# A change to a kernel

A Trainium2 kernel in Tile. Each change is traced through the code before it is run; then its result is given, and at the end why.

## The inputs

From the reference program:

~~~python
kernel_name = 'mk_gnn_ffn_d2_gnn_r32_13c8d6'
~~~

The reference program's inputs, by name, type and shape:

~~~text
x: float32 [3125, 256]
src: int32 [53125]
dst: int32 [53125]
edge_attr_16: float32 [53125, 16]
L0_gnn_mW1: float32 [528, 512]
L0_gnn_mb1: float32 [512]
L0_gnn_mW2: float32 [512, 256]
L0_gnn_mb2: float32 [256]
L0_gnn_uW1: float32 [512, 512]
L0_gnn_ub1: float32 [512]
L0_gnn_uW2: float32 [512, 256]
L0_gnn_ub2: float32 [256]
L0_ffn_sW1: float32 [256, 256]
L0_ffn_sb1: float32 [256]
L0_ffn_sW2: float32 [256, 128]
L0_ffn_sb2: float32 [128]
L0_ffn_sW3: float32 [128, 256]
L0_ffn_sb3: float32 [256]
L0_ffn_eW1: float32 [4, 256, 128]
L0_ffn_eb1: float32 [4, 128]
L0_ffn_eW2: float32 [4, 128, 64]
L0_ffn_eb2: float32 [4, 64]
L0_ffn_eW3: float32 [4, 64, 256]
L0_ffn_eb3: float32 [4, 256]
L0_ffn_gW: float32 [256, 4]
L0_ffn_gb: float32 [4]
L1_gnn_W_l1: float32 [256, 256]
L1_gnn_b1: float32 [256]
L1_gnn_W_r1: float32 [256, 256]
L1_gnn_W_l2: float32 [256, 256]
L1_gnn_b2: float32 [256]
L1_gnn_W_r2: float32 [256, 256]
L1_ffn_attention_mask: float32 [8, 1, 1, 128]
L1_ffn_wr: float32 [256, 1]
L1_ffn_br: float32 [1]
L1_ffn_w1: float32 [256, 1024]
L1_ffn_b1: float32 [1024]
L1_ffn_w2: float32 [1024, 256]
L1_ffn_b2: float32 [256]
~~~

## The kernel

This version passes the check below. Parts that the changes do not touch are left out, as marked.

~~~python
from contextlib import ExitStack
import concourse.bass as bass
import concourse.tile as tile
from concourse import mybir
from concourse.masks import make_identity
from concourse._compat import with_exitstack
F32 = mybir.dt.float32
F16 = mybir.dt.float16
I32 = mybir.dt.int32
AF = mybir.ActivationFunctionType
OP = mybir.AluOpType
AX = mybir.AxisListType
P = 128
N, E, D, HID = 3125, 53125, 256, 512
NB = -(-N // P)
NP = NB * P
TAIL = N - (NB - 1) * P
ET = -(-E // P)
ETAIL = E - (ET - 1) * P
GB = 4
GROUPS = [(k, min(GB, NB - k)) for k in range(0, NB, GB)]
UB = 2
PAIRS = [(k, min(UB, NB - k)) for k in range(0, NB, UB)]
EPS = 1e-5
HW = HID + 1
NE = 4
KEEP = max(1, N // 2) - 1
WIN = 48
BN, NBK = 32, -(-N // 32)
CAP, ROUNDS = 640, 5
FULL = 3
RW = HID + 3
# ... lines 33 to 35 left out
NCH = 8
def window(t):
    q, i = divmod(t, 2)
    return min(max(15 * q + q // 16 - 20 + 7 * i, 0), NP - WIN)
@with_exitstack
def gnn_ffn_kernel(ctx: ExitStack, tc: tile.TileContext, a: dict, out: bass.AP):
    nc = tc.nc
    assert ET % GB == 0
    const = ctx.enter_context(tc.tile_pool(name="const", bufs=1))
    dram = ctx.enter_context(tc.tile_pool(name="dram", bufs=1, space=bass.MemoryType.DRAM))
    rings = []
    def ring(stack, bufs=8):
        rings.append(stack.enter_context(tc.tile_pool(name="psum", bufs=bufs, space=bass.MemoryType.PSUM)))
    small = ctx.enter_context(tc.tile_pool(name="small", bufs=3))
    work = ctx.enter_context(tc.tile_pool(name="work", bufs=3))
    def bank(name):
        return rings[-1].tile([P, 512], F32, tag="bank", name=name)
    x = const.tile([P, NB, D], F32, name="x")
# ... lines 54 to 57 left out
    ident = const.tile([P, P], F32, name="ident")
    make_identity(nc, ident)
    cols = const.tile([P, P], F32, name="cols")
    nc.gpsimd.iota(cols, pattern=[[1, P]], base=0, channel_multiplier=0, allow_small_or_imprecise_dtypes=True)
    rowid = const.tile([P, 1], F32, name="rowid")
    nc.gpsimd.iota(rowid, pattern=[[0, 1]], base=0, channel_multiplier=1, allow_small_or_imprecise_dtypes=True)
    before = const.tile([P, P], F32, name="before")
    nc.vector.tensor_scalar(before, cols, rowid, None, op0=OP.is_lt)
    eps = const.tile([P, 1], F32, name="eps")
    nc.vector.memset(eps, EPS)
    def load(pool, name, shape, src, eng=None):
        t = pool.tile(shape, F32, name=name)
        (eng or nc.sync).dma_start(t, src)
        return t
    def weight(pool, name, w):
        k, m = w.shape
        if k <= P:
            return load(pool, name, [k, 1, m], w.rearrange("(o k) m -> k o m", o=1))
        return load(pool, name, [P, k // P, m], w.rearrange("(k p) m -> p k m", p=P))
    def row_bias(pool, name, b, n):
        return load(pool, name, [P, n], bass.AP(tensor=b.tensor, offset=b.offset, ap=[[0, P], [1, n]]))
    def col_bias(pool, name, b, n):
        q = min(n, P)
        return load(pool, name, [q, n // q], b.rearrange("(m q) -> q m", q=q))
    def copy(dst, src):
        nc.scalar.activation(dst, src, AF.Copy)
    def layernorm_rows(k0, nb, add_to_x):
        mv = small.tile([P, GB, 2], F32, name="mv")
        for i in range(nb):
            st = small.tile([P, 6], F32, name="st")
            nc.vector.bn_stats(st, x[:, k0 + i, :])
            nc.vector.bn_aggr(mv[:, i, :], st)
        rstd = small.tile([P, GB], F32, name="rstd")
# ... lines 91 to 93 left out
        for i in range(nb):
            xn = work.tile([P, D], F32, name="xn", bufs=4)
            nc.vector.tensor_scalar(xn, x[:, k0 + i, :], mv[:, i, 0:1], rstd[:, i:i + 1],
                                    op0=OP.subtract, op1=OP.mult)
            if add_to_x:
                nc.gpsimd.tensor_tensor(out=x[:, k0 + i, :], in0=x[:, k0 + i, :], in1=xn, op=OP.add)
            xns.append(xn)
        return xns
    def layernorm_turn(xns, xT):
        for i, xn in enumerate(xns):
            pt = bank("pt")
            for c in range(2):
                nc.tensor.transpose(pt[:, c * P:(c + 1) * P], xn[:, c * P:(c + 1) * P], ident)
            copy(xT[:, :, i * P:(i + 1) * P], pt[:, :D].rearrange("p (c n) -> p c n", c=2))
    def layernorm(k0, nb, xT, add_to_x):
        layernorm_turn(layernorm_rows(k0, nb, add_to_x), xT)
    tab_a = dram.tile([NP, HID], F32, name="tab_a")
    tab_b = dram.tile([NP, HID], F32, name="tab_b")
    hsum = dram.tile([NP + P, HW], F32, name="hsum")
    K0 = H0 // P
    adj = dram.tile([NB * NP + P, P], F32, name="adj")
    half0 = adj[:K0 * NP, :].rearrange("(s b) c -> s (b c)", b=K0)
    half1 = adj[K0 * NP:NB * NP, :].rearrange("(s b) c -> s (b c)", b=NB - K0)
    cbuf = dram.tile([NBK * CAP + ET * P, RW], F32, name="cbuf")
    dflat = dram.tile([ET, P], F32, name="dflat")
    zres = dram.tile([NP, 2 * D], F32, name="zres")
    xT0 = dram.tile([P, 2, NP], F32, name="xT0")
# ... lines 121 to 123 left out
    wl0 = l0.enter_context(tc.tile_pool(name="wl0", bufs=1))
    le = ExitStack()
    ep = le.enter_context(tc.tile_pool(name="edge", bufs=1))
    def edge_ends(pool):
        for name in ("src", "dst"):
            t = pool.tile([P, ET], I32, name=name)
            nc.vector.memset(t[:, ET - 1:ET], NBK * BN if name == "src" else N - 1)
            nc.sync.dma_start(t[:, :ET - 1], a[name + "_main"])
            nc.sync.dma_start(t[:ETAIL, ET - 1:ET], a[name + "_tail"])
            yield t
    src, dst = edge_ends(ep)
    empty = ep.tile([P, 2 * RW], F32, name="empty")
    nc.vector.memset(empty, 0.0)
    def clear(b0, nb, r0):
        per = (CAP - r0 * P) // P
        to = bass.AP(tensor=cbuf.tensor, offset=cbuf.offset + (b0 * CAP + r0 * P) * RW,
                     ap=[[per * RW, P], [CAP * RW, nb], [1, per * RW]])
        for i in range(0, per, 2):
            n = min(2, per - i) * RW
            nc.scalar.dma_start(bass.AP(tensor=to.tensor, offset=to.offset + i * RW,
                                        ap=[[per * RW, P], [CAP * RW, nb], [1, n]]),
                                empty[:, :n].unsqueeze(1).to_broadcast([P, nb, n]))
    for b0 in range(0, NBK - 1, 16):
        clear(b0, min(16, NBK - 1 - b0), FULL)
    clear(NBK - 1, 1, FULL - 1)
    with tc.tile_pool(name="tab", bufs=2) as tp:
        mw1 = weight(tp, "mw1", a["L0_gnn_mW1"][0:2 * D])
        mb1 = row_bias(tp, "mb1", a["L0_gnn_mb1"], HID)
        for k0, nb in GROUPS:
            xT = tp.tile([P, 2, GB * P], F32, name="xTa")
            layernorm(k0, nb, xT, True)
            nc.sync.dma_start(xT0[:, :, k0 * P:(k0 + nb) * P], xT[:, :, :nb * P])
            for k in range(k0, k0 + nb):
                at = slice((k - k0) * P, (k - k0 + 1) * P)
                for h, tab in enumerate((tab_a, tab_b)):
# ... lines 159 to 162 left out
                    t = tp.tile([P, HID], F32, name=f"t{h}", bufs=3)
                    if h == 0:
                        nc.vector.tensor_tensor(t, pp, mb1, op=OP.add)
                    else:
                        copy(t, pp)
                    nc.sync.dma_start(tab[k * P:(k + 1) * P, :], t)
    mw2 = weight(wl0, "mw2", a["L0_gnn_mW2"])
    mb2 = load(wl0, "mb2", [1, D], a["L0_gnn_mb2"].rearrange("(o m) -> o m", o=1))
    uw1 = weight(wl0, "uw1", a["L0_gnn_uW1"])
    ub1 = col_bias(wl0, "ub1", a["L0_gnn_ub1"], HID)
    uw2 = weight(wl0, "uw2", a["L0_gnn_uW2"])
    ub2 = row_bias(wl0, "ub2", a["L0_gnn_ub2"], D)
# ... lines 175 to 180 left out
    ew1 = wl0.tile([P, NE, 2, 128], F32, name="ew1")
    ew2 = wl0.tile([P, NE, 64], F32, name="ew2")
    ew3 = wl0.tile([65, NE, D], F32, name="ew3")
# ... lines 184 to 190 left out
    gw = weight(wl0, "gw", a["L0_ffn_gW"])
    gbias = row_bias(wl0, "gbias", a["L0_ffn_gb"], NE)
    lr1 = wl0.tile([P, 2, 2 * D], F32, name="lr1")
    for j, w in enumerate("lr"):
        nc.sync.dma_start(lr1[:, :, j * D:(j + 1) * D], a[f"L1_gnn_W_{w}1"].rearrange("(k p) m -> p k m", p=P))
    b1 = row_bias(wl0, "b1", a["L1_gnn_b1"], D)
    placing, prep = ExitStack(), ExitStack()
    pl = placing.enter_context(tc.tile_pool(name="placing", bufs=1))
    tmp = prep.enter_context(tc.tile_pool(name="prep", bufs=1))
    wrel = tmp.tile([P, ET], F32, name="wrel")
    nc.gpsimd.iota(wrel[:].rearrange("p (a b i) -> p a b i", b=16, i=2), pattern=[[241, ET // 32], [15, 16], [7, 2]],
                   base=-20, channel_multiplier=0, allow_small_or_imprecise_dtypes=True)
    nc.vector.tensor_scalar(wrel, wrel, 0.0, float(NP - WIN), op0=OP.max, op1=OP.min)
    half = const.tile([P, 1], F32, name="half")
    nc.vector.tensor_scalar(half, rowid, 64.0, None, op0=OP.is_ge)
    inrow = const.tile([P, 1], F32, name="inrow")
    nc.vector.scalar_tensor_tensor(inrow, half, -64.0, rowid, op0=OP.mult, op1=OP.add)
    thr = pl.tile([P, ET // 2], F32, name="thr")
    pairs = wrel[:].rearrange("p (q i) -> p q i", i=2)
    nc.vector.tensor_tensor(thr, pairs[:, :, 1], pairs[:, :, 0], op=OP.subtract)
    nc.vector.scalar_tensor_tensor(thr, thr, half, pairs[:, :, 0], op0=OP.mult, op1=OP.add)
    nc.vector.tensor_scalar(thr, thr, inrow, None, op0=OP.add)
    d_f = tmp.tile([P, ET], F32, name="d_f")
    nc.vector.tensor_copy(d_f, dst)
    for t0 in range(0, ET, P):
        n = min(P, ET - t0)
        pt = bank("ptd")
        nc.tensor.transpose(pt[:n, :P], d_f[:, t0:t0 + n], ident)
        dT = tmp.tile([P, P], F32, name="dT", bufs=2)
        nc.vector.tensor_copy(dT[:n], pt[:n, :P])
        nc.sync.dma_start(dflat[t0:t0 + n, :], dT[:n])
    bad = pl.tile([P, 6], F32, name="bad")
    nc.vector.memset(bad, 0.0)
    nc.vector.tensor_tensor(wrel, d_f, wrel, op=OP.subtract)
    scr = tmp.tile([P, ET], F32, name="scr")
    nc.vector.tensor_scalar(scr, wrel, 0.0, None, op0=OP.is_lt, op1=OP.add, accum_out=bad[:, 0:1])
    nc.vector.tensor_scalar(scr, wrel, float(WIN - 1), None, op0=OP.is_gt, op1=OP.add, accum_out=bad[:, 1:2])
    field = pl.tile([P, ET, 3], F32, name="field")
    b_i = tmp.tile([P, ET], I32, name="b_i")
    nc.vector.tensor_scalar(b_i, src, BN.bit_length() - 1, None, op0=OP.logical_shift_right)
    bk = pl.tile([P, ET], F16, name="bk")
    nc.vector.tensor_copy(bk, b_i)
    base = pl.tile([P, ET], F32, name="base")
    past = pl.tile([P, ET], F32, name="past")
    nc.gpsimd.iota(past, pattern=[[P, ET]], base=NBK * CAP, channel_multiplier=1, allow_small_or_imprecise_dtypes=True)
    nc.vector.scalar_tensor_tensor(base, b_i, float(CAP), past, op0=OP.mult, op1=OP.subtract)
    nc.vector.tensor_scalar(b_i, src, BN - 1, None, op0=OP.bitwise_and)
    nc.vector.tensor_copy(scr, b_i)
    nc.vector.tensor_scalar(field[:, :, 0], scr, 1.0, None, op0=OP.add)
    hi = tmp.tile([P, ET], F32, name="hi")
# ... lines 241 to 244 left out
    over = tmp.tile([P, ET], F32, name="over")
    nc.vector.scalar_tensor_tensor(field[:, :, 1], scr, 4.0, hi, op0=OP.mult, op1=OP.add)
    nc.vector.tensor_scalar(over, d_f, float(H0), float(P - 4), op0=OP.is_ge, op1=OP.mult)
    nc.vector.scalar_tensor_tensor(field[:, :, 1], over, 1.0, field[:, :, 1], op0=OP.add, op1=OP.add)
    nc.vector.tensor_scalar(over, hi, -4.0, 0.0, op0=OP.add, op1=OP.max)
    nc.vector.scalar_tensor_tensor(over, over, float(W0 - W1), d_f, op0=OP.mult, op1=OP.add)
    nc.vector.scalar_tensor_tensor(over, hi, -float(W0), over, op0=OP.mult, op1=OP.add)
    nc.vector.tensor_scalar(field[:, :, 2], over, 1.0, None, op0=OP.add)
    later = const.tile([P, P], F16, name="later")
    nc.vector.tensor_scalar(later, cols, rowid, None, op0=OP.is_gt)
    ones = const.tile([P, P], F16, name="ones")
    nc.vector.memset(ones, 1.0)
    one = const.tile([P, 1], F32, name="one")
    nc.vector.memset(one, 1.0)
    ids = const.tile([P, 512], F16, name="ids")
    nc.gpsimd.iota(ids, pattern=[[1, 512]], base=0, channel_multiplier=0, allow_small_or_imprecise_dtypes=True)
    prior = const.tile([P, NE, NE], F32, name="prior")
    nc.gpsimd.iota(prior, pattern=[[1, NE], [-1, NE]], base=0, channel_multiplier=0, allow_small_or_imprecise_dtypes=True)
    nc.vector.tensor_scalar(prior, prior, 0.0, None, op0=OP.is_gt)
    nodes = const.tile([P, BN], F32, name="nodes")
    nc.vector.tensor_scalar(nodes, cols[:, :BN], 1.0, None, op0=OP.add)
    prep.close()
    with tc.tile_pool(name="deal", bufs=3) as dp, tc.tile_pool(name="win", bufs=1) as wp:
        RB = 8
        wins = []
        for i in range(RB):
            t = wp.tile([P, HID], F32, name=f"win{i}")
            for h in (0, 64):
                nc.sync.dma_start(t[h + WIN:h + 64, :], a["L0_gnn_mW1"][2 * D:2 * D + 16])
            wins.append(t)
        run = dp.tile([P, NBK], F16, name="run", bufs=3)
        nc.vector.memset(run, 0.0)
        pos = {}
        def place(t0, run):
            oh = dp.tile([P, GB, NBK], F16, name="oh")
            nc.vector.tensor_tensor(oh, ids[:, :NBK].unsqueeze(1).to_broadcast([P, GB, NBK]),
                                    bk[:, t0:t0 + GB].unsqueeze(2).to_broadcast([P, GB, NBK]), op=OP.is_equal)
            pk = bank("pk")
            out = pk[:, :GB * NBK].rearrange("p (g b) -> p g b", g=GB)
            nc.tensor.matmul(out, lhsT=later, rhs=oh, start=True, stop=False)
            for i in range(1, GB):
                nc.tensor.matmul(out[:, i:, :], lhsT=ones, rhs=oh[:, i - 1:i, :].to_broadcast([P, GB - i, NBK]),
                                 start=False, stop=False)
            nc.tensor.matmul(out, lhsT=ones, rhs=run.unsqueeze(1).to_broadcast([P, GB, NBK]), start=False, stop=True)
            four = dp.tile([P, NBK], F16, name="four")
            with nc.allow_low_precision("whole numbers up to four"):
                nc.vector.tensor_reduce(four, oh[:].rearrange("p g b -> p b g"), axis=AX.X, op=OP.add)
            nxt = dp.tile([P, NBK], F16, name="run", bufs=3)
            nc.vector.tensor_tensor(nxt, run, four, op=OP.add)
            own = dp.tile([P, GB, NBK], F32, name="own")
            nc.vector.tensor_tensor(own, out, oh, op=OP.mult)
            rank = dp.tile([P, GB], F32, name="rankb")
            nc.vector.tensor_reduce(rank, own, axis=AX.X, op=OP.add)
            to = dp.tile([P, GB], I32, name="to", bufs=6)
            row = dp.tile([P, GB], F32, name="rowb")
            nc.vector.tensor_tensor(row, rank, base[:, t0:t0 + GB], op=OP.add)
            nc.vector.scalar_tensor_tensor(row, rank, float(CAP), row, op0=OP.is_lt, op1=OP.mult)
            nc.vector.tensor_tensor(to, row, past[:, t0:t0 + GB], op=OP.add)
            return to, nxt
        def shares(t0):
            np_ = NCH // 2
            dd = dp.tile([P, np_, P], F32, name="dd", bufs=2)
            lh = dp.tile([P, np_, P], F32, name="lh", bufs=3)
            for i, h in enumerate((0, 64)):
                nc.sync.dma_start(dd[h:h + WIN], bass.AP(tensor=dflat.tensor, offset=dflat.offset + (t0 + i) * P,
                                                         ap=[[0, WIN], [2 * P, np_], [1, P]]))
                ea = a["ea_t"]
                m = np_ - (t0 + NCH >= ET and i == 1)
                nc.sync.dma_start(lh[h + WIN:h + 64, :m], bass.AP(tensor=ea.tensor, offset=ea.offset + (t0 + i) * P,
                                                                  ap=[[E, 16], [2 * P, m], [1, P]]))
                if m < np_:
                    nc.sync.dma_start(lh[h + WIN:h + 64, m, :ETAIL], ea[:, (ET - 1) * P:])
            for h in (0, 64):
                q0 = t0 // 2
                nc.vector.tensor_tensor(lh[h:h + WIN], dd[h:h + WIN],
                                        thr[h:h + WIN, q0:q0 + np_].unsqueeze(2).to_broadcast([WIN, np_, P]),
                                        op=OP.is_equal)
            return lh
        lhs = {}
        dealt = []
        def edges_before(run):
            pk = bank("pk")
            nc.tensor.matmul(pk[:, :NBK], lhsT=ones, rhs=run, start=True, stop=True)
            return pk[:, :NBK - 1]
        chunks = range(ET // GB)
        cut0 = max(c for c in chunks if all(window(t) + WIN <= H0 for t in range(c * GB)))
        cut1 = min(c for c in chunks if all(window(t) >= H0 for t in range(c * GB, ET)))
        for c in range(-2, ET // GB):
            if c + 2 in (cut0, cut1):
                few = dp.tile([P, NBK - 1], F32, name="few", bufs=1)
                first_half = c + 2 == cut0
                nc.vector.tensor_scalar(few, edges_before(run), float(BOTH0 if first_half else BOTH1), None,
                                        op0=OP.is_lt if first_half else OP.is_gt, op1=OP.add,
                                        accum_out=bad[:, 4:5] if first_half else bad[:, 5:6])
            if c + 2 < ET // GB:
                pos[c + 2], run = place((c + 2) * GB, run)
                if (c + 2) % 2 == 0:
                    lhs[(c + 2) // 2] = shares((c + 2) * GB)
            if c < 0:
                continue
            rt = dp.tile([P, GB, RW], F32, name="rt", bufs=4)
            nc.vector.tensor_copy(rt[:, :, HID:], field[:, c * GB:(c + 1) * GB, :])
            lh = lhs[c // 2]
            for q in range(2):
                t = c * GB + 2 * q
                w = wins[(t // 2) % RB]
                for i, h in enumerate((0, 64)):
                    o = window(t + i)
                    nc.sync.dma_start(w[h:h + WIN, :], tab_b[o:o + WIN, :])
                got = []
                for i, h in enumerate((0, 64)):
                    n = min(P, E - (t + i) * P)
                    pc = bank("pc")
                    nc.tensor.matmul(pc[:n], lhsT=lh[h:h + 64, (t % NCH) // 2, :n], rhs=w[h:h + 64, :],
                                     start=True, stop=True)
                    got.append((n, pc))
                for i, (n, pc) in enumerate(got):
                    at = 2 * q + i
                    copy(rt[:n, at, :HID], pc[:n])
                    one_of = nc.gpsimd.indirect_dma_start(
                        out=cbuf[:], out_offset=bass.IndirectOffsetOnAxis(ap=pos[c][:n, at:at + 1], axis=0),
                        in_=rt[:n, at, :], in_offset=None)
                    tc.declare_no_dep(one_of.ins, group="deal", reason="no two edges have one place")
                    tc.add_to_no_dep_group("deal", one_of.ins)
                    dealt.append(one_of.ins)
        pk = bank("pk")
        nc.tensor.matmul(pk[:, :NBK], lhsT=ones, rhs=run, start=True, stop=True)
        most = dp.tile([P, NBK], F32, name="most", bufs=1)
        nc.vector.tensor_scalar(most, pk[:, :NBK], float(CAP), None, op0=OP.is_gt, op1=OP.add, accum_out=bad[:, 2:3])
        nc.vector.tensor_scalar(most[:, :NBK - 1], pk[:, :NBK - 1], float(FULL * P), None, op0=OP.is_lt, op1=OP.add,
                                accum_out=bad[:, 3:4])
        last = dp.tile([P, 1], F32, name="lastb", bufs=1)
        nc.vector.tensor_scalar(last, pk[:, NBK - 1:NBK], float((FULL - 1) * P), None, op0=OP.is_lt)
        nc.vector.tensor_tensor(bad[:, 3:4], bad[:, 3:4], last, op=OP.add)
        rest = dp.tile([P, 1], F32, name="rest", bufs=1)
        nc.vector.tensor_reduce(rest, bad, axis=AX.X, op=OP.add)
        pf = bank("pf")
        nc.tensor.matmul(pf[:1, :1], lhsT=rest, rhs=one, start=True, stop=True)
        fits = const.tile([1, 1], I32, name="fits")
        nc.vector.tensor_scalar(fits, pf[:1, :1], 0.5, None, op0=OP.is_lt)
    def dense(dst, wT, xs, n, bias, func=AF.Relu):
        pd = bank("pd")
        m = dst.shape[0]
        for c, (w, v) in enumerate(zip(wT, xs)):
            nc.tensor.matmul(pd[:m, :n], lhsT=w, rhs=v, start=c == 0, stop=c == len(xs) - 1)
        nc.scalar.activation(dst, pd[:m, :n], func, bias=bias)
    st = {}
    def update(k0, nb, sums):
        n = nb * P
        xT = st["up"].tile([P, 2, UB * P], F32, name="xT0g")
        nc.sync.dma_start(xT[:, :, :n], xT0[:, :, k0 * P:k0 * P + n])
        hT = st["up"].tile([P, 4, UB * P], F32, name="hT", bufs=1)
        deg = st["up"].tile([1, UB * P], F32, name="deg", bufs=1)
        for i in range(nb):
# ... lines 399 to 403 left out
            pg = bank("pdeg")
            nc.tensor.matmul(pg[:1, :P], lhsT=h0[:, HID:HW], rhs=ident, start=True, stop=True)
            nc.vector.tensor_copy(deg[:, i * P:(i + 1) * P], pg[:1, :P])
            yield
        aT = st["up"].tile([P, 2, UB * P], F32, name="aT", bufs=1)
        for m in range(2):
            pd = bank("pagg")
            for c in range(4):
                nc.tensor.matmul(pd[:, :n], lhsT=mw2[:, c, m * P:(m + 1) * P], rhs=hT[:, c, :n],
                                 start=c == 0, stop=False)
            nc.tensor.matmul(pd[:, :n], lhsT=mb2[:, m * P:(m + 1) * P], rhs=deg[:, :n], start=False, stop=True)
            nc.vector.tensor_copy(aT[:, m, :n], pd[:, :n])
            yield
        uT = st["up"].tile([P, 4, UB * P], F32, name="uT", bufs=1)
# ... lines 418 to 421 left out
        for i in range(nb):
            k = k0 + i
            nc.gpsimd.tensor_tensor(out=x[:, k, :], in0=x[:, k, :], in1=ub2, op=OP.add)
            po = bank("pupd")
            for c in range(4):
# ... lines 427 to 430 left out
    def gate(xT, nb):
# ... lines 432 to 436 left out
        def tile4(name):
            return small.tile([P, nb, NE], F32, name=name, tag=f"{name}_{nb}")
        def col(name):
            return small.tile([P, nb], F32, name=name, tag=f"{name}_{nb}")
        def wide(t):
            return t.unsqueeze(2).to_broadcast([P, nb, NE])
        g = tile4("g")
        nc.vector.tensor_tensor(g, pg[:, :nb * NE].rearrange("p (b e) -> p b e", e=NE),
                                gbias.unsqueeze(1).to_broadcast([P, nb, NE]), op=OP.add)
        top = col("top")
        nc.vector.tensor_reduce(top, g, axis=AX.X, op=OP.max)
# ... lines 448 to 451 left out
        nc.vector.reciprocal(tot, tot)
        nc.vector.tensor_tensor(g, g, wide(tot), op=OP.mult)
        place = tile4("place")
        ahead = small.tile([P, nb, NE, NE], F32, name="ahead", tag=f"ahead_{nb}")
        equal = small.tile([P, nb, NE, NE], F32, name="equal", tag=f"equal_{nb}")
        for b in range(nb):
            other = g[:, b, :].unsqueeze(1).to_broadcast([P, NE, NE])
            own = g[:, b, :].unsqueeze(2).to_broadcast([P, NE, NE])
            nc.vector.tensor_tensor(ahead[:, b], other, own, op=OP.is_gt)
            nc.vector.tensor_tensor(equal[:, b], other, own, op=OP.is_equal)
        nc.vector.tensor_tensor(equal, equal, prior.unsqueeze(1).to_broadcast([P, nb, NE, NE]), op=OP.mult)
        nc.vector.tensor_tensor(ahead, ahead, equal, op=OP.add)
        nc.vector.tensor_reduce(place, ahead, axis=AX.X, op=OP.add)
        w = tile4("w")
        nc.scalar.activation(w, g, AF.Exp)
        nc.vector.scalar_tensor_tensor(w, place, 2.0, w, op0=OP.is_lt, op1=OP.mult)
        nc.vector.tensor_reduce(tot, w, axis=AX.X, op=OP.add)
        nc.vector.reciprocal(tot, tot)
        nc.vector.tensor_tensor(w, w, wide(tot), op=OP.mult)
        return w
    def experts(k0, nb, xT):
# ... lines 473 to 476 left out
        h1 = st["up"].tile([P, 2, UB * P], F32, name="sh1", bufs=1)
# ... lines 478 to 480 left out
        h2 = st["up"].tile([P, UB * P], F32, name="sh2", bufs=1)
        e2 = st["up"].tile([65, NE, UB * P], F32, name="e2", bufs=1)
        nc.gpsimd.memset(e2[64:65], 1.0)
        before_last = []
        for e in range(NE + 1):
# ... lines 486 to 489 left out
            if e < NE:
                e1 = st["up"].tile([P, UB * P], F32, name="e1")
# ... lines 492 to 494 left out
        for i in range(nb):
            k = k0 + i
            blk = slice(i * P, (i + 1) * P)
            nc.gpsimd.tensor_tensor(out=x[:, k, :], in0=x[:, k, :], in1=sb3, op=OP.add)
            po = bank("psh")
            nc.tensor.matmul(po[:, :D], lhsT=h2[:, blk], rhs=sw3[:, 0, :], start=True, stop=True)
            nc.vector.tensor_tensor(x[:, k, :], po[:, :D], x[:, k, :], op=OP.add)
            for e in range(NE):
                pe = bank("pex")
                nc.tensor.matmul(pe[:, :D], lhsT=e2[:, e, blk], rhs=ew3[:, e, :], start=True, stop=True)
                nc.vector.scalar_tensor_tensor(x[:, k, :], pe[:, :D], w[:, i, e:e + 1], x[:, k, :],
                                               op0=OP.mult, op1=OP.add)
            yield
    def sends(k0, nb, xT):
        for i in range(nb):
            k = k0 + i
            pz = bank("pz")
            for c in range(2):
                nc.tensor.matmul(pz, lhsT=xT[:, c, i * P:(i + 1) * P], rhs=lr1[:, c, :], start=c == 0, stop=c == 1)
            zt = st["up"].tile([P, 2 * D], F32, name="zt")
            copy(zt[:, :D], pz[:, :D])
            nc.vector.tensor_tensor(zt[:, D:], pz[:, D:], b1, op=OP.add)
            nc.sync.dma_start(zres[k * P:(k + 1) * P, :], zt)
            yield
    def normal(group, name):
        xns = layernorm_rows(*group, False)
        yield
        xT = st["up"].tile([P, 2, UB * P], F32, name=name, bufs=1)
        layernorm_turn(xns, xT)
        yield
        return xT
    def finish_nodes(group, sums):
        yield from update(*group, sums)
        xT = yield from normal(group, "xT1")
        yield from experts(*group, xT)
        xT = yield from normal(group, "xT2")
        yield from sends(*group, xT)
    def edges_by_bucket():
        with tc.tile_pool(name="bk", bufs=2) as bp, tc.tile_pool(name="upd", bufs=2) as up, \
                tc.tile_pool(name="pA", bufs=2, space=bass.MemoryType.PSUM) as pA, \
                tc.tile_pool(name="pH", bufs=1, space=bass.MemoryType.PSUM) as pH, ExitStack() as es:
            ring(es, 3)
            st["up"] = up
            for hf, w in ((half0, W0), (half1, W1)):
                left = NP - NBK * BN
                flat = hf[NBK * BN:, :].rearrange("s (h l) -> (s h) l", l=w)
                cn = bp.tile([P, W1], F32, name="cn", bufs=5)
                nc.vector.memset(cn, 0.0)
                for o in range(0, 4 * left, P):
                    nc.sync.dma_start(flat[o:o + P, :], cn[:, :w])
            def begin(g):
                nb = min(4, NBK - 4 * g)
                ag = bp.tile([P, HID], F32, name="ag")
                nc.sync.dma_start(ag[:nb * BN], tab_a[g * P:g * P + nb * BN, :])
                return dict(g=g, nb=nb, m=nb * BN, ag=ag, oa={}, ob=[])
            def fetch(u, r):
                cb = bp.tile([P, 4, RW], F32, name="cb", bufs=3)
                nc.sync.dma_start(cb[:, :u["nb"]], bass.AP(tensor=cbuf.tensor,
                                                           offset=cbuf.offset + (4 * u["g"] * CAP + r * P) * RW,
                                                           ap=[[RW, P], [CAP * RW, u["nb"]], [1, RW]]))
                return cb
            def halves(u, r):
                return (0,) * (r * P < BOTH1) + (1,) * (r * P >= BOTH0) if u["nb"] == 4 else (0, 1)
            def which(u, r, cb):
                nb, m = u["nb"], u["m"]
                os_ = bp.tile([P, 4, BN], F32, name="os", bufs=3)
                nc.vector.tensor_tensor(os_[:, :nb], nodes.unsqueeze(1).to_broadcast([P, nb, BN]),
                                        cb[:, :nb, HID:HID + 1].to_broadcast([P, nb, BN]), op=OP.is_equal)
                flat = os_[:].rearrange("p j s -> p (j s)")[:, :m]
                if r == 0:
                    u["oss"] = bp.tile([P, P], F32, name="oss")
                    nc.gpsimd.tensor_copy(u["oss"][:, :m], flat)
                else:
                    nc.gpsimd.tensor_tensor(out=u["oss"][:, :m], in0=u["oss"][:, :m], in1=flat, op=OP.add)
                return os_
            def turned(u, os_):
                m = u["m"]
                pt = bank("pt")
                nc.tensor.transpose(pt[:m, :P], os_[:].rearrange("p j s -> p (j s)")[:, :m], ident)
                oT = bp.tile([P, P], F32, name="oT", bufs=2)
                copy(oT[:m], pt[:m, :P])
                return oT
            def ends_of(u, r, cb):
                ob = bp.tile([P, 4, W1], F16, name="ob", bufs=8)
                u["ob"].append(ob)
                w = W0 if halves(u, r) == (0,) else W1
                for i in halves(u, r):
                    oa = bp.tile([P, 4, P], F16, name="oa", bufs=12)
                    u["oa"][r, i] = oa
                    for j in range(u["nb"]):
                        nc.gpsimd.tensor_scalar(oa[:, j, :], ids[:, 1 + i * P:1 + (i + 1) * P],
                                                cb[:, j, HID + 1:HID + 2], None, op0=OP.is_equal)
                for j in range(u["nb"]):
                    nc.vector.tensor_scalar(ob[:, j, :w], ids[:, 1:w + 1], cb[:, j, HID + 2:HID + 3], None,
                                            op0=OP.is_equal)
            def spread(u, oT):
                got = []
                for j in range(0, u["nb"], 2):
                    pa = pA.tile([P, 2, HID], F32, name="pa")
                    for i in range(2):
                        at = slice((j + i) * BN, (j + i + 1) * BN)
                        nc.tensor.matmul(pa[:, i, :], lhsT=oT[at, :], rhs=u["ag"][at, :], start=True, stop=True)
                    got.append(pa)
                return got
            def hidden_units(u, cb, pas):
                got = []
                for j, pa in zip(range(0, u["nb"], 2), pas):
                    h = bp.tile([P, 2, HID], F32, name="hb", bufs=4)
                    nc.vector.tensor_tensor(h, pa, cb[:, j:j + 2, :HID], op=OP.add)
                    nc.scalar.activation(h, h, AF.Relu)
                    got.append(h)
                return got
            def by_source(u, r, os_, hs):
                if r == 0:
                    u["ph"] = pH.tile([P, HID], F32, name="ph")
                for j in range(u["nb"]):
                    nc.tensor.matmul(u["ph"][j * BN:(j + 1) * BN, :], lhsT=os_[:, j, :], rhs=hs[j // 2][:, j % 2, :],
                                     start=r == 0, stop=r == ROUNDS - 1)
            def close(u):
                m = u["m"]
                hs = bp.tile([P, HW], F32, name="hsb", bufs=3)
                copy(hs[:m, :HID], u["ph"][:m])
                pt = bank("pt")
                nc.tensor.matmul(pt[:m, :1], lhsT=u["oss"][:, :m], rhs=one, start=True, stop=True)
                copy(hs[:m, HID:HW], pt[:m, :1])
                if m < P:
                    nc.vector.memset(hs[m:], 0.0)
                return hs
            def counts(u):
                for j in range(u["nb"]):
                    for i, (hf, w) in enumerate(((half0, W0), (half1, W1))):
                        pn = bank("pn")
                        rs = [r for r in range(ROUNDS) if (r, i) in u["oa"]]
                        for r in rs:
                            nc.tensor.matmul(pn[:, :w], lhsT=u["oa"][r, i][:, j, :], rhs=u["ob"][r][:, j, :w],
                                             start=r == rs[0], stop=r == rs[-1])
                        cn = bp.tile([P, W1], F32, name="cn", bufs=5)
                        copy(cn[:, :w], pn[:, :w])
                        b = 4 * u["g"] + j
                        nc.sync.dma_start(hf[b * BN:(b + 1) * BN, :].rearrange("s (h l) -> (s h) l", l=w), cn[:, :w])
                        yield
            steps = [(g, r) for g in range(NB) for r in range(ROUNDS)]
            units, cbs, oss, sums = {}, {}, {}, {}
            tally, nodes_left = iter(()), iter(())
            def take(it, n=1):
                for _ in range(n):
                    next(it, None)
            def step(i):
                g, r = steps[i]
                return units[g], r
            def ahead_of(i):
                if i < len(steps):
                    g, r = steps[i]
                    if r == 0:
                        units[g] = begin(g)
                    cbs[i] = fetch(units[g], r)
# ... lines 651 to 658 left out
            for i, (g, r) in enumerate(steps):
# ... lines 660 to 673 left out
                if more:
                    pas = spread(v[0], oT)
                take(tally, 1 if u["nb"] == 4 else 8)
                if i + 2 < len(steps):
                    oss[i + 2] = which(*step(i + 2), cbs[i + 2])
                take(nodes_left)
                if r == ROUNDS - 1:
                    sums[g] = close(u)
                    take(tally, 8)
# ... lines 683 to 690 left out
    def edges_by_scatter(ep):
        src, dst = edge_ends(ep)
        mw1e = load(ep, "mw1e", [16, HID], a["L0_gnn_mW1"][2 * D:2 * D + 16])
        with tc.tile_pool(name="gath", bufs=3) as gp, tc.tile_pool(name="sel", bufs=3) as sp:
            zero = ep.tile([P, HW], F32, name="zero")
            nc.vector.memset(zero, 0.0)
            def fill(t, rows, width):
                per = rows // P * width
                flat = t.rearrange("(p r) c -> p (r c)", p=P)
                step = zero.shape[1]
                for o in range(0, per, step):
                    n = min(step, per - o)
                    nc.sync.dma_start(flat[:, o:o + n], zero[:, :n])
            fill(hsum, NP + P, HW)
            fill(adj, NB * NP + P, P)
            def ints(name, src, scalar, op):
                t = ep.tile([P, ET], I32, name=name)
                nc.vector.tensor_scalar(t, src, scalar, None, op0=op)
                return t
            key = ep.tile([P, 2, ET], F32, name="key")
            nc.vector.tensor_copy(key[:, 0, :], src)
            d_hi = ints("d_hi", dst, 7, OP.logical_shift_right)
            nc.vector.scalar_tensor_tensor(key[:, 1, :], src, float(K0), d_hi, op0=OP.mult, op1=OP.add)
            jump = ep.tile([P, ET], F32, name="jump")
            nc.vector.tensor_scalar(jump, src, float(NB - 2 * K0), float(K0 * NP - K0), op0=OP.mult, op1=OP.add)
            nc.vector.scalar_tensor_tensor(jump, dst, float(H0), jump, op0=OP.is_ge, op1=OP.mult)
            nc.vector.tensor_tensor(key[:, 1, :], key[:, 1, :], jump, op=OP.add)
            d_lo = ints("d_lo", dst, P - 1, OP.bitwise_and)
            d_col = ep.tile([P, ET], F32, name="d_col")
            nc.vector.tensor_copy(d_col, d_lo)
            spare = ep.tile([P, 2], F32, name="spare")
            off = ep.tile([P, 2, ET], F32, name="off")
            for j, base in enumerate((NP, NB * NP)):
                nc.vector.tensor_scalar(spare[:, j:j + 1], rowid, float(base), None, op0=OP.add)
                nc.vector.tensor_scalar(off[:, j, :], key[:, j, :], spare[:, j:j + 1], None, op0=OP.subtract)
            def same(j, t0):
                pk = bank("pk")
                for i in range(GB):
                    nc.tensor.transpose(pk[:, i * P:(i + 1) * P], key[:, j, t0 + i:t0 + i + 1].to_broadcast([P, P]), ident)
                s = sp.tile([P, GB, P], F32, name=f"s{j}")
                nc.vector.tensor_tensor(s, pk.rearrange("p (g e) -> p g e", g=GB),
                                        key[:, j, t0:t0 + GB].unsqueeze(2).to_broadcast([P, GB, P]), op=OP.is_equal)
                sl = sp.tile([P, GB, P], F32, name="sl", bufs=1)
                nc.vector.tensor_tensor(sl, s, before.unsqueeze(1).to_broadcast([P, GB, P]), op=OP.mult)
                earlier = sp.tile([P, GB], F32, name=f"earlier{j}")
                nc.vector.tensor_reduce(earlier, sl, axis=AX.X, op=OP.add)
                row = sp.tile([P, GB], F32, name=f"row{j}")
                nc.vector.scalar_tensor_tensor(row, earlier, 0.0, off[:, j, t0:t0 + GB], op0=OP.is_equal, op1=OP.mult)
                to = sp.tile([P, GB], I32, name=f"to{j}", bufs=5)
                nc.vector.tensor_scalar(to, row, spare[:, j:j + 1], None, op0=OP.add)
                return s, to
            def tiles(t0):
                return [(i, t0 + i, min(P, E - (t0 + i) * P)) for i in range(GB)]
            def gather(i, t, n):
                pair = []
                for name, tab, node in (("ga", tab_a, src), ("gb", tab_b, dst)):
                    g = gp.tile([P, HID], F32, name=name, bufs=3 * GB)
                    nc.gpsimd.indirect_dma_start(out=g[:n], out_offset=None, in_=tab[:],
                                                 in_offset=bass.IndirectOffsetOnAxis(ap=node[:n, t:t + 1], axis=0))
                    pair.append(g)
                return pair
            def scatter(tab, row, rows):
                nc.gpsimd.indirect_dma_start(out=tab[:], out_offset=bass.IndirectOffsetOnAxis(ap=row, axis=0),
                                             in_=rows, in_offset=None, compute_op=OP.add)
            def moves(t0, todo):
# ... lines 756 to 764 left out
                ea = gp.tile([16, GB * P], F32, name="ea", bufs=3)
                nc.sync.dma_start(ea[:, :ne], a["ea_t"][:, t0 * P:t0 * P + ne])
                return ea, got
            def selections(t0):
                s, to = same(0, t0)
                cnt = sp.tile([P, GB], F32, name="cnt")
                nc.vector.tensor_reduce(cnt, s, axis=AX.X, op=OP.add)
                sa, toa = same(1, t0)
                oh = sp.tile([P, GB, P], F32, name="oh")
                nc.vector.tensor_tensor(oh, cols.unsqueeze(1).to_broadcast([P, GB, P]),
                                        d_col[:, t0:t0 + GB].unsqueeze(2).to_broadcast([P, GB, P]), op=OP.is_equal)
                return s, to, cnt, sa, toa, oh
            def messages(t0, ea, got):
                hidden = []
                for i, t, n in tiles(t0):
                    ga, gb = got[i]
                    pe = bank("pe")
                    nc.tensor.matmul(pe[:n], lhsT=ea[:, i * P:i * P + n], rhs=mw1e, start=True, stop=True)
                    nc.vector.tensor_tensor(ga[:n], pe[:n], ga[:n], op=OP.add)
                    nc.vector.tensor_tensor(ga[:n], ga[:n], gb[:n], op=OP.add)
                    h = gp.tile([P, HID], F32, name="h", bufs=2 * GB)
                    nc.scalar.activation(h[:n], ga[:n], AF.Relu)
                    hidden.append(h)
                return hidden
            def sums(t0, hidden, s, to, cnt, sa, toa, oh):
# ... lines 790 to 793 left out
                for i, t, n in tiles(t0):
                    ph = bank("ph")
                    nc.tensor.matmul(ph[:n], lhsT=s[:n, i, :n], rhs=hidden[i][:n], start=True, stop=True)
                    hs = gp.tile([P, HW], F32, name="hs", bufs=2 * GB)
# ... lines 798 to 800 left out
                    cs = gp.tile([P, P], F32, name="cs", bufs=2 * GB)
# ... lines 802 to 824 left out
    with cmp.Else():
        with ExitStack() as es:
            ring(es)
            with tc.tile_pool(name="keys", bufs=1) as kp:
                edges_by_scatter(kp)
            st["up"] = es.enter_context(tc.tile_pool(name="upd", bufs=2))
            for k0, nb in PAIRS:
                got = []
                for k in range(k0, k0 + nb):
                    hs = st["up"].tile([P, HW], F32, name="h0")
# ... lines 835 to 840 left out
    wl1 = ctx.enter_context(tc.tile_pool(name="wl1", bufs=1, side="right"))
    lr2 = wl1.tile([P, 2, 2 * D], F32, name="lr2")
# ... lines 843 to 846 left out
    late = ctx.enter_context(tc.tile_pool(name="late", bufs=1))
# ... lines 848 to 853 left out
    xT3 = late.tile([P, 2, NP], F32, name="xT3")
    wcol = late.tile([P, NB], F32, name="wcol")
    with tc.tile_pool(name="conv", bufs=1) as cp, tc.tile_pool(name="slab", bufs=2) as slp:
        z1 = cp.tile([P, NB, D + 1], F32, name="z1")
# ... lines 858 to 861 left out
        z2 = cp.tile([P, NB, D], F32, name="z2")
        rdeg = cp.tile([P, NB], F32, name="rdeg")
        def summed(k, z, width):
            slab = slp.tile([P, NB, P], F32, name="slab")
            rows, o = (half0, k) if k < K0 else (half1, k - K0)
            nc.sync.dma_start(slab, rows[:, o * P:(o + 1) * P].rearrange("(k p) c -> p k c", p=P))
            pa = bank("padj")
            for c in range(NB):
                nc.tensor.matmul(pa[:, :width], lhsT=slab[:, c, :], rhs=z[:, c, :], start=c == 0, stop=c == NB - 1)
            return pa
        def hidden_layer(k, pa):
            nc.vector.tensor_scalar(rdeg[:, k:k + 1], pa[:, D:D + 1], 1.0, None, op0=OP.max)
            nc.vector.reciprocal(rdeg[:, k:k + 1], rdeg[:, k:k + 1])
            h = slp.tile([P, D], F32, name="hc")
            res = slp.tile([P, D], F32, name="res", bufs=3)
# ... lines 877 to 882 left out
            hT = slp.tile([P, 2, P], F32, name="hcT")
# ... lines 884 to 894 left out
        for k0, nb in GROUPS:
# ... lines 896 to 906 left out
    with tc.tile_pool(name="ffn", bufs=2) as fp, tc.tile_pool(name="rank", bufs=1) as rp:
        wrow = rp.tile([P, NP], F32, name="wrow")
        for k0, nb in GROUPS:
# ... lines 910 to 913 left out
        ahead = rp.tile([P, NB, 3], F32, name="ahead3")
        nc.vector.memset(ahead, 0.0)
        for k in range(NB):
            w = wcol[:, k:k + 1]
            end = min(N, (k + 1) * P)
            scr = rp.tile([P, NP], F32, name="scr")
# ... lines 920 to 926 left out
        mw = rp.tile([P, NB], F32, name="mw")
        nc.vector.tensor_reduce(mw, ahead, axis=AX.X, op=OP.add)
        nc.vector.scalar_tensor_tensor(mw, mw, float(KEEP), wcol, op0=OP.is_lt, op1=OP.mult)
        for k0, nb in GROUPS:
            n = nb * P
            gT = fp.tile([P, 8, GB * P], F32, name="gT")
# ... lines 933 to 935 left out
            for i in range(nb):
# ... lines 937 to 941 left out
                y = fp.tile([P, D], F32, name="y", bufs=4)
                nc.vector.tensor_tensor(y, py[:, :D], fb2, op=OP.add)
                o = fp.tile([P, D], F32, name="o", bufs=4)
# ... lines 945 to 947 left out
_AS_GIVEN = [
# ... lines 949 to 955 left out
def kernel(**inputs):
# ... lines 957 to 970 left out
    for name, v in laid.items():
        arrays[f"in_{name}_dram"] = v
        args[name] = nc.dram_tensor(f"in_{name}_dram", v.shape, _mybir.dt.from_np(v.dtype), kind="ExternalInput").ap()
    out = nc.dram_tensor("out_0_dram", (N, D), _mybir.dt.from_np(_np.dtype("float32")), kind="ExternalOutput").ap()
# ... lines 975 to 979 left out
~~~

## The check

Each version is built for the chip and then run in the instruction-level simulator with its race detector on. The run must end, and the outputs must be finite and agree with the reference within bounds. A version can fail by a data race, a semaphore race, a deadlock, NaN or inf, wrong values, a read of memory that it has not written, or a refusal by the build. The simulator fills memory that was never written with NaN and refuses most reads of bytes that still belong to an earlier tile. Tile gives a tile its slot at its first write; tiles of one tag take their slots in the order in which the code first writes them, while other ready work may be reordered; a deadlock over slots is found when the kernel is built. The race detector takes semaphore waits and drains, with what follows from them, as order. Queue order serves between TensorE's matmuls and transposes, except in the row-tile case below; on another engine it does not order a compute instruction's write after an earlier compute instruction's read, whatever the distance. It also counts as data races, when nothing orders them, two engines on one PSUM bank and 32-partition quadrant, reads included; two matmuls from different row tiles of one tiling mode into one bank and quadrant; and two Pool instructions in which different Q7 cores both read or both write the same 16 partitions, the cores being counted from each operand's start partition. A wait on an engine's compute instruction covers its earlier compute instructions. Most reads of SBUF or PSUM bytes last written under another tensor's name are refused, padding included.

## Change 1, to the kernel above

~~~diff
--- before.py
+++ after.py
@@ -132,20 +132,6 @@
             nc.sync.dma_start(t[:ETAIL, ET - 1:ET], a[name + "_tail"])
             yield t
     src, dst = edge_ends(ep)
-    empty = ep.tile([P, 2 * RW], F32, name="empty")
-    nc.vector.memset(empty, 0.0)
-    def clear(b0, nb, r0):
-        per = (CAP - r0 * P) // P
-        to = bass.AP(tensor=cbuf.tensor, offset=cbuf.offset + (b0 * CAP + r0 * P) * RW,
-                     ap=[[per * RW, P], [CAP * RW, nb], [1, per * RW]])
-        for i in range(0, per, 2):
-            n = min(2, per - i) * RW
-            nc.scalar.dma_start(bass.AP(tensor=to.tensor, offset=to.offset + i * RW,
-                                        ap=[[per * RW, P], [CAP * RW, nb], [1, n]]),
-                                empty[:, :n].unsqueeze(1).to_broadcast([P, nb, n]))
-    for b0 in range(0, NBK - 1, 16):
-        clear(b0, min(16, NBK - 1 - b0), FULL)
-    clear(NBK - 1, 1, FULL - 1)
     with tc.tile_pool(name="tab", bufs=2) as tp:
         mw1 = weight(tp, "mw1", a["L0_gnn_mW1"][0:2 * D])
         mb1 = row_bias(tp, "mb1", a["L0_gnn_mb1"], HID)
@@ -194,6 +180,7 @@
     for j, w in enumerate("lr"):
         nc.sync.dma_start(lr1[:, :, j * D:(j + 1) * D], a[f"L1_gnn_W_{w}1"].rearrange("(k p) m -> p k m", p=P))
     b1 = row_bias(wl0, "b1", a["L1_gnn_b1"], D)
+    taken = const.tile([P, NBK], F32, name="taken")
     placing, prep = ExitStack(), ExitStack()
     pl = placing.enter_context(tc.tile_pool(name="placing", bufs=1))
     tmp = prep.enter_context(tc.tile_pool(name="prep", bufs=1))
@@ -252,6 +239,8 @@
     nc.vector.tensor_scalar(field[:, :, 2], over, 1.0, None, op0=OP.add)
     later = const.tile([P, P], F16, name="later")
     nc.vector.tensor_scalar(later, cols, rowid, None, op0=OP.is_gt)
+    place_of = const.tile([P, ROUNDS], F32, name="place_of")
+    nc.gpsimd.iota(place_of, pattern=[[P, ROUNDS]], base=0, channel_multiplier=1, allow_small_or_imprecise_dtypes=True)
     ones = const.tile([P, P], F16, name="ones")
     nc.vector.memset(ones, 1.0)
     one = const.tile([P, 1], F32, name="one")
@@ -369,6 +358,7 @@
                     dealt.append(one_of.ins)
         pk = bank("pk")
         nc.tensor.matmul(pk[:, :NBK], lhsT=ones, rhs=run, start=True, stop=True)
+        nc.vector.tensor_copy(taken, pk[:, :NBK])
         most = dp.tile([P, NBK], F32, name="most", bufs=1)
         nc.vector.tensor_scalar(most, pk[:, :NBK], float(CAP), None, op0=OP.is_gt, op1=OP.add, accum_out=bad[:, 2:3])
         nc.vector.tensor_scalar(most[:, :NBK - 1], pk[:, :NBK - 1], float(FULL * P), None, op0=OP.is_lt, op1=OP.add,
@@ -546,7 +536,7 @@
                 nb = min(4, NBK - 4 * g)
                 ag = bp.tile([P, HID], F32, name="ag")
                 nc.sync.dma_start(ag[:nb * BN], tab_a[g * P:g * P + nb * BN, :])
-                return dict(g=g, nb=nb, m=nb * BN, ag=ag, oa={}, ob=[])
+                return dict(g=g, nb=nb, m=nb * BN, ag=ag, oa={}, ob=[], live={})
             def fetch(u, r):
                 cb = bp.tile([P, 4, RW], F32, name="cb", bufs=3)
                 nc.sync.dma_start(cb[:, :u["nb"]], bass.AP(tensor=cbuf.tensor,
@@ -555,11 +545,26 @@
                 return cb
             def halves(u, r):
                 return (0,) * (r * P < BOTH1) + (1,) * (r * P >= BOTH0) if u["nb"] == 4 else (0, 1)
+            def g_last(u):
+                return int(u["nb"] < 4)
             def which(u, r, cb):
                 nb, m = u["nb"], u["m"]
                 os_ = bp.tile([P, 4, BN], F32, name="os", bufs=3)
-                nc.vector.tensor_tensor(os_[:, :nb], nodes.unsqueeze(1).to_broadcast([P, nb, BN]),
-                                        cb[:, :nb, HID:HID + 1].to_broadcast([P, nb, BN]), op=OP.is_equal)
+                if (r + 1) * P <= (FULL - (g_last(u))) * P:
+                    nc.vector.tensor_tensor(os_[:, :nb], nodes.unsqueeze(1).to_broadcast([P, nb, BN]),
+                                            cb[:, :nb, HID:HID + 1].to_broadcast([P, nb, BN]), op=OP.is_equal)
+                else:
+                    buckets = taken[:, 4 * u["g"]:4 * u["g"] + nb]
+                    live = bp.tile([P, 4], F32, name="live", bufs=3)
+                    bits = bp.tile([P, 4], I32, name="bits", bufs=3)
+                    nc.vector.tensor_scalar(live[:, :nb], buckets, place_of[:, r:r + 1], None, op0=OP.is_gt)
+                    nc.vector.tensor_scalar(bits[:, :nb], live[:, :nb], -1.0, None, op0=OP.mult)
+                    for j in range(nb):
+                        nc.vector.tensor_scalar(os_[:, j, :], nodes, cb[:, j, HID:HID + 1], live[:, j:j + 1],
+                                                op0=OP.is_equal, op1=OP.mult)
+                        c_bits = cb[:, j, :HID].bitcast(I32)
+                        nc.vector.tensor_scalar(c_bits, c_bits, bits[:, j:j + 1], None, op0=OP.bitwise_and)
+                    u["live"][r] = live
                 flat = os_[:].rearrange("p j s -> p (j s)")[:, :m]
                 if r == 0:
                     u["oss"] = bp.tile([P, P], F32, name="oss")
@@ -582,8 +587,12 @@
                     oa = bp.tile([P, 4, P], F16, name="oa", bufs=12)
                     u["oa"][r, i] = oa
                     for j in range(u["nb"]):
-                        nc.gpsimd.tensor_scalar(oa[:, j, :], ids[:, 1 + i * P:1 + (i + 1) * P],
-                                                cb[:, j, HID + 1:HID + 2], None, op0=OP.is_equal)
+                        ends = ids[:, 1 + i * P:1 + (i + 1) * P], cb[:, j, HID + 1:HID + 2]
+                        if r in u["live"]:
+                            nc.gpsimd.tensor_scalar(oa[:, j, :], *ends, u["live"][r][:, j:j + 1],
+                                                    op0=OP.is_equal, op1=OP.mult)
+                        else:
+                            nc.gpsimd.tensor_scalar(oa[:, j, :], *ends, None, op0=OP.is_equal)
                 for j in range(u["nb"]):
                     nc.vector.tensor_scalar(ob[:, j, :w], ids[:, 1:w + 1], cb[:, j, HID + 2:HID + 3], None,
                                             op0=OP.is_equal)
~~~

### Trace

1. The diff in order.
 - Hunk 1 removes `empty` (pool `edge`), its memset, and all `clear` DMAs into `cbuf` on the ScalarE queue.
 - Hunk 2 adds `taken`, [128, NBK] F32 in `const`.
 - Hunk 3 adds `place_of`, [128, 5] F32, by a Pool iota.
 - Hunk 4 copies `pk[:, :NBK]` (PSUM) into `taken` on VectorE.
 - Hunk 5 adds `live={}` to each unit.
 - Hunk 6 adds `g_last` and, in `which`, the tags `live` and `bits` (bufs 3), a masked `os_`, and an in-place AND over `cb[:, j, :HID]`.
 - Hunk 7 gives `oa` a second scalar, `live[:, j:j+1]`, on Pool.

2. Constants: NBK = ceil(3125/32) = 98, NB = 25, CAP = 640, FULL = 3, ROUNDS = 5, RW = 515, GB = 4. Units 0 to 23 have nb = 4; unit 24 has nb = min(4, 98-96) = 2, m = 64.

3. Which `cbuf` rows lose their writer? `clear(b0, .., FULL)` covered ranks 384..639 of buckets 0..96, and the last call covered ranks 256..639 of bucket 97. The scatter writes only the ranks below each bucket's count. Lower ranks are guaranteed by `bad[:, 3:4]`: a count below `FULL * P` (or `(FULL - 1) * P` for the last bucket) makes `fits` 0 and selects the other branch. So only ranks from the count up to 639 are now unwritten, and `fetch` brings them in at r = 3, 4 (also r = 2 in unit 24). In the simulator they hold NaN.

4. Does the mask pick exactly those rows? `run` counts per partition and bucket, and `ones` sums it over partitions, so `taken[p, b]` is the bucket's count in every partition. `place_of[p, r]` = p + 128r, the rank that `fetch` puts in partition p. Ranks are exclusive: `later` is 1 where column > row, so a matmul counts only edges of lower partition, plus earlier tiles and `run`. Ranks are therefore 0..count-1, and `taken > place_of` is true precisely on written rows. For a count of 540 at r = 4, partitions 0..27 (ranks 512..539) are live and partition 28 is not. Padded edges have src 3136, bucket 98, outside ids 0..97, so they do not count.

5. Which rounds take the mask? The test `(r + 1) * P <= (FULL - (g_last(u))) * P` is true for r = 0, 1, 2 in units 0..23, and for r = 0, 1 in unit 24. There r = 2 is masked, which covers bucket 97's ranks 256..383; bucket 96 is full there and is live throughout. All unwritten rows are masked rounds.

6. Does NaN survive in `os_`? `is_equal` of a node number with NaN gives 0, then `mult` by live 0 gives 0. Finite. Both pointer scalars, the `cb` column and the `live` column, are F32, and the Trainium skill's DVE page on scalar operands requires two pointer scalars to share a dtype. Unit 24 writes `os_[:, 0..1]` and reads 64 columns of it, so nothing unwritten is used.

7. Does NaN survive in the hidden part? `bits` = live * -1.0 stored to I32: -1 or 0 (-0.0 converts to 0). `c_bits` ANDs each word with it. The same page states that in raw-bit mode a 4-byte pointer scalar reaches the lane as raw bits, so -1 keeps the F32 word and 0 makes it +0.0. Input and output are the same addresses, with no shifted overlap. `hidden_units` then adds `pa` (transposed `os_`, zero in dead rows) and 0: finite. `by_source` multiplies zero by finite.

8. Do columns HID+1 and HID+2 escape? They are not ANDed. `oa` compares against NaN and gives 0, then multiplies by live. `ob` is unmasked, but comparison with NaN is also 0, and with any stale value it is 0 or 1, which a zero `oa` row cancels in `counts`. No NaN reaches a matmul. If an unseen call ran `ends_of` before `which`, `oa` would miss the mask but the comparison with NaN would still be 0.

9. Ordering of the in-place AND. Is `cb` read by `hidden_units` before the AND? `spread` needs `oT`, which comes from `turned(os_)`, which needs `which` of the same step; `which` issues the AND. `hidden_units` takes the `pas` of `spread`, so it is coded later, and Tile places the semaphore wait. `fetch` of step j+3 into the slot waits on all readers. The call lines 651 to 673 are left out, but this data order holds.

10. Can `live` with bufs=3 deadlock? Its readers are `which` and `ends_of`, and `ends_of` also reads `cb`, which has bufs=3 and advances on every step. A fourth `live` comes no sooner than the third step after the first, when the `cb` slot of the first must already be free of `ends_of`. `bits` is read only in `which`. No new cycle.

11. Writers and readers across engines. `taken` is copied by VectorE from `pk` in PSUM after `stop=True`; the following `most` instructions read the same bank on VectorE too. `place_of` is written by Pool and read by VectorE, `live` by VectorE and read by Pool: separate tiles, tracked dependencies. The Pool operands of the changed instructions all start at partition 0 in SBUF, so in them cores keep to their own partitions.

12. With the clears gone, does `fetch` still wait for the data? Each scatter names `out=cbuf[:]`, so `fetch` depends on every scatter; the no-dependency group covers scatter against scatter only. The removed ScalarE DMAs were ordered before scatters.

13. Space: `const` grows by 392 + 20 bytes plus padding, `bk` by small tiles; `edge` loses 4120 bytes. The growth is small and the full total cannot be formed.

14. Remaining doubt: is copying unwritten DRAM into `cb` itself refused? The stated check refuses bytes of an earlier tile and fills unwritten memory with NaN; `cbuf` has its own tile and no earlier owner there. The fetched NaN is present in `cb` "on the way", so a check at the DMA itself would end in E or G. The masks show that the values are discarded before any arithmetic that keeps them.

15. Weighing: the riskiest access is the `fetch` of unwritten ranks, closed by `bitwise_and` with `bits` and by the comparisons with `live`. No race, slot cycle or illegal operand was found. The forecast is a pass, with the reservation of step 14.

Verdict before the run: it passes the check (chance of passing: 64 in 100).

### Result

The version produced NaN or inf.

~~~text
NonfiniteError: cbuf_89 has 1545 nan elements, 0.5859375%
~~~

## Trying a fix

Step 14 named this doubt. `fetch` reads unwritten `cbuf` rows: 1545 is three rows of 515, and 0.5859375% is three of its 128 × 4 rows. Masks in `which` come after that read. Masked rounds must read only dealt rows, so `fetch` must choose them from `taken`.

~~~diff
--- before.py
+++ after.py
@@ -540,4 +540,17 @@
             def fetch(u, r):
                 cb = bp.tile([P, 4, RW], F32, name="cb", bufs=3)
+                if r >= FULL - g_last(u):
+                    b0, nb = 4 * u["g"], u["nb"]
+                    skip = bp.tile([P, 4], F32, name="skip", bufs=3)
+                    nc.vector.tensor_scalar(skip[:, :nb], taken[:, b0:b0 + nb], place_of[:, r:r + 1], None, op0=OP.is_gt)
+                    nc.vector.tensor_scalar(skip[:, :nb], skip[:, :nb], float(r * P), None, op0=OP.mult)
+                    rows = bp.tile([P, 4], I32, name="rows", bufs=3)
+                    for j in range(nb):
+                        nc.vector.tensor_scalar(rows[:, j:j + 1], skip[:, j:j + 1], rowid, float((b0 + j) * CAP),
+                                                op0=OP.add, op1=OP.add)
+                    for j in range(nb):
+                        nc.gpsimd.indirect_dma_start(out=cb[:, j, :], out_offset=None, in_=cbuf[:],
+                                                     in_offset=bass.IndirectOffsetOnAxis(ap=rows[:, j:j + 1], axis=0))
+                    return cb
                 nc.sync.dma_start(cb[:, :u["nb"]], bass.AP(tensor=cbuf.tensor,
                                                            offset=cbuf.offset + (4 * u["g"] * CAP + r * P) * RW,
~~~

A live place gathers its own row; a dead one gathers rank p of its bucket, which the `bad` test guarantees was dealt, and the masks cancel it. Row numbers stay below 62720, exact in F32. `skip` and `rows` add little space. The main risk is a simulator that checks all of `in_=cbuf[:]` instead of the gathered rows; a second is the AND on `c_bits`, which the first fault may have kept from running. Chance of passing: 62 in 100.

The patched version passed the check.

The run confirms that no fetch reads an unwritten `cbuf` row, and that the AND on `c_bits` passes; it was not run on a chip. The patch cures the fault and keeps the masks. It gives up the single plain load of each masked round for one gather a bucket, and the AND now clears finite data that zero `os_` already cancels. "Masked rounds must read only dealt rows" is too strong: initialized rows would also serve.

## Why change 1 failed

A load needs every row it reads to have been written, even when a later mask discards some of them. The rule comes from the check and its message, which names the DMA's source and not `cb`. Before the change the `clear` calls supplied this for the ranks above the guaranteed ones; the masks in `which` cannot, since they act on the finished copy.

On a chip (not run) the printed `bitwise_and`, and `live` in `os_` and `oa`, discard the stale rows; only the checker objects.

The trace in hindsight. Steps 3 and 5 placed the unwritten rows, and steps 6 and 8 followed their NaN through the masks. Step 14 asked the deciding question and closed it wrongly: "The masks show that the values are discarded before any arithmetic that keeps them." That assumed NaN counts only once an arithmetic result keeps it.

The printed order was enough to doubt this: `which` takes the finished `cb` as its argument. With 53125 edges for 98 buckets of 640 places, dead rows in the masked rounds were certain, so step 15's "closed by `bitwise_and`" named a line that comes too late. The patched version settles the matter before the load instead, by taking the row numbers from `taken`.

To carry over. When a change drops the initialization of a DRAM buffer and masks the unused rows later, check whether a DMA still reads those rows: this checker reports NaN in the DMA's source, before any mask on the SBUF copy can act.
